# A change to a kernel

A Trainium2 kernel in raw Bass. Each change is traced through the code before it is run; then its result is given, and at the end why.

## The inputs

The reference program's inputs, by name, type and shape:

~~~text
x: float32 [4, 256, 256]
ctx_2048: float32 [4, 64, 256]
itok_BxS_0_1023: int32 [4, 256]
L0_xattn_ln_w: float32 [256]
L0_xattn_ln_b: float32 [256]
L0_xattn_wq: float32 [2048, 256]
L0_xattn_wq_scale: float32 []
L0_xattn_q_in_scale: float32 [256]
L0_xattn_wqx: float32 [2048, 256]
L0_xattn_wqx_scale: float32 []
L0_xattn_qx_in_scale: float32 [256]
L0_xattn_wk: float32 [1024, 256]
L0_xattn_wk_scale: float32 []
L0_xattn_k_in_scale: float32 [256]
L0_xattn_wv: float32 [1024, 256]
L0_xattn_wv_scale: float32 []
L0_xattn_v_in_scale: float32 [256]
L0_xattn_w_kv_x: float32 [2048, 256]
L0_xattn_qln_w: float32 [128]
L0_xattn_qln_b: float32 [128]
L0_xattn_kln_w: float32 [128]
L0_xattn_kln_b: float32 [128]
L0_xattn_qxln_w: float32 [128]
L0_xattn_qxln_b: float32 [128]
L0_xattn_kxln_w: float32 [128]
L0_xattn_kxln_b: float32 [128]
L0_xattn_wproj: float32 [256, 4096]
L0_xattn_proj_w_scale: float32 []
L0_xattn_proj_in_scale: float32 []
L0_xattn_proj_smooth: float32 [4096]
L0_ffn_gate_weight: float32 [32, 256]
L0_ffn_gate_up_proj: float32 [32, 192, 256]
L0_ffn_down_proj: float32 [32, 256, 96]
L0_ffn_similarity: float32 [32, 32]
L1_xattn_W_kvc: float32 [256, 64]
L1_xattn_W_dq: float32 [256, 96]
L1_xattn_W_uq: float32 [96, 2048]
L1_xattn_W_qr: float32 [96, 1024]
L1_xattn_W_uk: float32 [64, 2048]
L1_xattn_W_kr: float32 [64, 64]
L1_xattn_W_uv: float32 [64, 2048]
L1_xattn_W_o: float32 [2048, 256]
L1_ffn_wq_gate: int32 [704, 256]
L1_ffn_s_gate: float32 [704]
L1_ffn_wq_up: int32 [704, 256]
L1_ffn_s_up: float32 [704]
L1_ffn_wq_down: int32 [256, 704]
L1_ffn_s_down: float32 [256]
~~~

## The kernel

This version passes the check below. Parts that the changes do not touch are left out, as marked.

~~~python
from contextlib import ExitStack
import concourse.bass as bass
from concourse import mybir
import numpy as np
ALU = mybir.AluOpType
ACT = mybir.ActivationFunctionType
F32 = mybir.dt.float32
FR = mybir.dt.float32r
BF = mybir.dt.bfloat16
U16 = mybir.dt.uint16
U32 = mybir.dt.uint32
I32 = mybir.dt.int32
X = mybir.AxisListType.X
PE, AC, DV, PO, SP = "pe", "ac", "dv", "po", "sp"
EPS = 1e-5
NEG = 1e30
class Queues:
# ... lines 18 to 22 left out
    def fresh(self, name):
        self.made += 1
        return self.ctx.enter_context(self.nc.semaphore(f"{name}{self.made}"))
    def do(self, e, fns, waits=()):
        if e not in self.sem or self.n[e] >= self.LIMIT:
            self.sem[e], self.n[e] = self.fresh(f"s_{e}_"), 0
        self.n[e] += 1
        self.q[e].append(("run", tuple(w for w in waits if w), fns if isinstance(fns, list) else [fns], self.sem[e], 1))
        return (self.sem[e], self.n[e])
    def dma(self, e, pairs, waits=()):
        s = self.fresh("d_")
        for i, (o, a) in enumerate(pairs):
            self.q[e].append(("dma", tuple(w for w in waits if w) if i == 0 else (), (o, a), s, 16))
        return (s, 16 * len(pairs))
    def wait(self, e, waits):
        self.q[e].append(("wait", tuple(waits), None, None, 0))
    def play(self, e, eng):
        seen = {}
        for kind, waits, what, s, inc in self.q[e]:
            for ws, wv in waits:
                if seen.get(ws.name, 0) < wv:
                    eng.wait_ge(ws, wv)
# ... lines 45 to 49 left out
            elif kind == "dma":
                eng.dma_start(what[0], what[1]).then_inc(s, inc)
class Ring:
    def __init__(self, n):
        self.n, self.at, self.users = n, 0, [[] for _ in range(n)]
    def take(self):
        i = self.at % self.n
        self.at += 1
        w, self.users[i] = self.users[i], []
        return i, w
    def free(self, i, *tokens):
        self.users[i] += tokens
def program(nc, A, out, stages=4):
    ctx = ExitStack()
    Q = Queues(nc, ctx)
    do = Q.do
    def bcast(ap, shape):
        return ap.to_broadcast(shape) if hasattr(ap, "to_broadcast") else ap.broadcast_to(shape)
    with ctx:
        def sb(name, shape, dt, c=ctx):
            return c.enter_context(nc.sbuf_tensor(name, shape, dt))
        PS = ctx.enter_context(nc.psum_tensor("PS", [128, 8, 512], F32))
        banks = Ring(8)
        xt = sb("xt", [128, 8, 256], F32)
        idf = sb("idf", [128, 128], F32)
        ctxT = sb("ctxT", [128, 2, 256], F32)
        st = sb("st", [128, 8, 6], F32)
        mv = sb("mv", [128, 8, 2], F32)
        rs = sb("rs", [128, 8], F32)
        xn = sb("xn", [128, 8, 256], F32)
        t_x = Q.dma(SP, [(xt[:], A["x"].rearrange("(c p) d -> p c d", p=128))])
        t_id = Q.dma(AC, [(idf[:], A["idf"])])
        t_ctx = Q.dma(AC, [(ctxT[:], A["ctxT"].rearrange("(k p) t -> p k t", p=128))])
        ve = sb("ve", [128, 8], F32)
        nt = sb("nt", [128, 84], F32)
        def newton(y, v, n, t):
            t = do(DV, lambda e: e.tensor_tensor(n, y, y, ALU.mult), [t])
            t = do(DV, lambda e: e.tensor_tensor(n, n, v, ALU.mult), [t])
            t = do(DV, lambda e: e.tensor_scalar(n, n, -0.5, 1.5, ALU.mult, ALU.add), [t])
            return do(DV, lambda e: e.tensor_tensor(y, y, n, ALU.mult), [t])
        def layernorm(src, ready, dst, free=()):
# ... lines 91 to 95 left out
            t = do(DV, lambda e: e.tensor_scalar(ve[:, :], mv[:, :, 1], EPS, None, ALU.add), [t_mv])
            t = do(AC, lambda e: e.activation(rs[:, :], ve[:, :], ACT.Sqrt), [t])
            t = do(DV, lambda e: e.reciprocal(rs[:, :], rs[:, :]), [t])
            t = newton(rs[:, :], ve[:, :], nt[:, 0:8], t)
            return [do(DV, lambda e, c=c: e.tensor_scalar(dst[:, c, :], src[:, c, :], mv[:, c, 0:1], rs[:, c:c + 1],
                                                          ALU.subtract, ALU.mult), [t]) for c in range(8)]
        def turn(src, t_src, evac):
            for k in range(2):
                for h in range(2):
                    b, w = banks.take()
                    t = do(PE, [lambda e, b=b, c=c, k=k: e.transpose(PS[:, b, (c % 4) * 128:(c % 4 + 1) * 128],
                                                                    src[:, c, k * 128:(k + 1) * 128], idf[:, :])
                                for c in range(4 * h, 4 * h + 4)], [*w, *t_src[4 * h:4 * h + 4], t_id])
                    banks.free(b, evac(k, h, b, t))
        c0 = ExitStack()
        with c0:
            vec = sb("vec", [128, 12], F32, c0)
            ln8 = sb("ln8", [128, 8], F32, c0)
            smo = sb("smo", [128, 32], F32, c0)
# ... lines 115 to 120 stand in the diff
            t_h0 = layernorm(xt, t_x, xn)
            t_hn = layernorm(xn, t_h0[-1], xn)
            t_iv = do(DV, lambda e: e.reciprocal(ivec[:].rearrange("p a b -> p (a b)"), vec[:, 4:12]), [t_vec])
            t_is = do(DV, lambda e: e.reciprocal(ismo[:, :], smo[:, :]), [t_vec])
            t_sp = do(DV, lambda e: e.tensor_tensor(sproj[:], sca[:, 4:5], sca[:, 5:6], ALU.mult), [t_vec])
            t_l8 = [do(DV, lambda e, j=j: e.tensor_scalar(ln8[:, j:j + 2], ln8[:, j:j + 2], float(128 ** -0.5), None, ALU.mult),
                       [t_vec]) for j in (0, 4)]
            t_ln = []
            cq = ExitStack()
            lnT = sb("lnT", [128, 2, 1024], F32, cq)
            def ev_ln(k, h, b, t):
                t = do(AC, lambda e: e.activation(lnT[:, k, h * 512:(h + 1) * 512], PS[:, b, :], ACT.Identity,
                                                  bias=vec[:, 2 + k:3 + k], scale=vec[:, k:k + 1]), [t, t_vec])
                t_ln.append(t)
                return t
            turn(xn, t_hn, ev_ln)
            def quant(y, tmpF, tmpT, dst, t_y, free):
                t = do(DV, lambda e: e.tensor_scalar(y, y, 448.0, -448.0, ALU.min, ALU.max), [*t_y])
                t = do(DV, lambda e: e.tensor_scalar(tmpF.bitcast(U16), y.bitcast(U16), 0x7F80, 0x0040,
                                                     ALU.bitwise_and, ALU.bitwise_or), [t, *free])
                t = do(DV, lambda e: e.tensor_scalar(tmpF, tmpF, 1.5 * 2.0 ** -6, None, ALU.max), [t])
                t = do(DV, lambda e: e.scalar_tensor_tensor(tmpT, tmpF, float(2 ** 20), y, ALU.mult, ALU.add), [t])
                return do(DV, lambda e: e.scalar_tensor_tensor(dst, tmpF, -float(2 ** 20), tmpT, ALU.mult, ALU.add), [t])
            t_xq = []
            with cq:
                yb = sb("yb0", [128, 2048], BF, cq)
                fb = sb("fb0", [128, 2048], BF, cq)
                tb = sb("tb0", [128, 2048], F32, cq)
                rb = sb("rb0", [128, 2048], F32, cq)
                nivec = sb("nivec", [128, 4, 2], F32, cq)
                t_niv = do(DV, lambda e: e.tensor_scalar(nivec[:], ivec[:], -1.0, None, ALU.mult), [t_iv])
                t_prev = []
                for i in range(4):
                    ts = []
                    for k in range(2):
                        q_, s_ = tb[:, k * 1024:(k + 1) * 1024], vec[:, 4 + 2 * i + k:5 + 2 * i + k]
                        r_ = rb[:, k * 1024:(k + 1) * 1024]
                        t = do(DV, lambda e, i=i, k=k, q_=q_: e.tensor_scalar(
                            q_, lnT[:, k, :], ivec[:, i, k:k + 1], None, ALU.mult), [t_iv, *t_ln, *t_prev])
                        t = do(DV, lambda e, k=k, q_=q_, s_=s_, r_=r_: e.scalar_tensor_tensor(
                            r_, q_, s_, lnT[:, k, :], ALU.mult, ALU.subtract), [t, *t_prev])
                        ts.append(do(DV, lambda e, i=i, k=k, q_=q_, r_=r_: e.scalar_tensor_tensor(
                            yb[:, k * 1024:(k + 1) * 1024], r_, nivec[:, i, k:k + 1], q_, ALU.mult, ALU.add), [t, t_niv]))
# ... lines 164 to 423 stand in the diff
                i, w = smr.take()
                b, bw = banks.take()
# ... lines 426 to 502 stand in the diff
                tx = do(DV, lambda e, b=b: e.scalar_tensor_tensor(xv, PS[:, b, :], sproj[:, 0:1], xv, ALU.mult, ALU.add),
# ... lines 504 to 561 stand in the diff
        def split(src, hi, lo, ready, users, eh=AC, el=DV):
            if eh == AC:
                th = do(AC, lambda e: e.activation(hi, src, ACT.Copy), [*ready, *users])
            else:
                th = do(eh, lambda e: e.tensor_copy(hi, src), [*ready, *users])
            tl = do(el, lambda e: e.tensor_tensor(lo, src, hi.bitcast(F32), ALU.subtract), [*ready, th, *users])
            return [th, tl]
        def split_turn(t_src, hi, lo, toks):
            def ev(k, h, b, t):
                ts = split(PS[:, b, :], hi[:, k, h * 512:(h + 1) * 512], lo[:, k, h * 512:(h + 1) * 512], [t], [])
                toks.extend(ts)
                return ts[1]
            turn(xn, t_src, ev)
        def gated(c, xh, xl, tx, ntile, tile, gate, t_extra, name):
            r4 = Ring(4)
            sg = [sb(f"{name}sg{i}", [128, 512], F32, c) for i in range(2)]
            hf = [sb(f"{name}hf{i}", [128, 512], F32, c) for i in range(2)]
            hh = [sb(f"{name}hh{i}", [128, 512], FR, c) for i in range(2)]
            hl = [sb(f"{name}hl{i}", [128, 512], FR, c) for i in range(2)]
# ... lines 581 to 583 left out
            def down(last):
                j, h, i, t_h, W, tw, release = pend.pop(0)
                fns = []
# ... lines 587 to 597 left out
            for j in range(ntile):
                W, tw, rel = tile(j)
                for h in range(2):
                    cols = slice(h * 512, (h + 1) * 512)
                    bs = []
                    for gu in range(2):
                        b, w = r4.take()
                        fns = []
# ... lines 606 to 622 left out
        with c1:
            if stages > 1:
                fence([*end, (Q.sem[PO], Q.n[PO])] if Q.n.get(PO) else end)
# ... lines 626 to 704 left out
                t_wt = do(DV, lambda e: e.tensor_tensor(v8[:], v8[:], up(s8[:], 8), ALU.mult), [t, ti])
# ... lines 706 to 1032 left out
        Q.wait(SP, [t_out])
# ... lines 1034 to 1049 left out
def layout(v):
# ... lines 1051 to 1056 left out
    L = "L0_xattn_"
# ... lines 1058 to 1064 left out
    o["sca"] = f(np.tile(np.stack([g[L + n].reshape(()) for n in (
        "wq_scale", "wqx_scale", "wk_scale", "wv_scale", "proj_w_scale", "proj_in_scale")])[None], (128, 1)))
# ... lines 1067 to 1119 left out
    A = {n: nc.dram_tensor(f"in_{n}", a.shape, mybir.dt.from_np(a.dtype), kind="ExternalInput").ap()
         for n, a in arrays.items()}
# ... lines 1122 to 1125 left out
~~~

## The check

Each version is built for the chip and then run in the instruction-level simulator with its race detector on. The run must end, and the outputs must be finite and agree with the reference within bounds. A version can fail by a data race, a semaphore race, a deadlock, NaN or inf, wrong values, a read of memory that it has not written, or a refusal by the build. The simulator fills memory that was never written with NaN and refuses most reads of bytes that still belong to an earlier tile.

## Change 1, to the kernel above

~~~diff
--- before.py
+++ after.py
@@ -115,6 +115,12 @@
             sca = sb("sca", [128, 6], F32, c0)
             t_vec = Q.dma(AC, [(vec[:], A["vec"]), (ln8[:], A["ln8"]), (smo[:], A["smo"]), (sca[:], A["sca"])])
             xq = [sb(f"xq{i}", [128, 2, 1024], FR, c0) for i in range(4)]
+            NWS = 3
+            wst = [sb(f"wst{i}", [128, 2, 256], F32, c0) for i in range(NWS)]
+            WH = sb("WH", [128, 2, 1536], FR, c0)
+            WL = sb("WL", [128, 2, 1536], FR, c0)
+            PH = sb("PH", [128, 8, 256], FR, c0)
+            PL = sb("PL", [128, 8, 256], FR, c0)
             ivec = sb("ivec", [128, 4, 2], F32, c0)
             ismo = sb("ismo", [128, 32], F32, c0)
             sproj = sb("sproj", [128, 1], F32, c0)
@@ -164,260 +170,259 @@
                     t = quant(yb[:, :], fb[:, :], tb[:, :], xq[i][:].rearrange("p k t -> p (k t)"), ts, t_prev)
                     t_prev = [t]
                     t_xq.append(t)
-            wst = [sb(f"wst{i}", [128, 2, 256], F32, c0) for i in range(2)]
-            wring = Ring(2)
-            WH = sb("WH", [128, 2, 1536], FR, c0)
-            WL = sb("WL", [128, 2, 1536], FR, c0)
-            w_users = []
-            PH = sb("PH", [128, 8, 256], FR, c0)
-            PL = sb("PL", [128, 8, 256], FR, c0)
+            wring = Ring(NWS)
+            w_users = [[] for _ in range(6)]
             p_users = []
-            KV = sb("KV", [128, 2, 256], F32, c0)
-            kv_users = []
+            def pieces(src, hi, lo, users, scale=None):
+                i, w = wring.take()
+                t = Q.dma(SP, [(wst[i][:], src)], w)
+                if scale is not None:
+                    for k in range(2):
+                        ts = do(PO, lambda e, i=i, k=k: e.tensor_scalar(
+                            wst[i][:, k, :], wst[i][:, k, :], scale[:, k:k + 1], None, ALU.mult), [t, t_vec])
+                    t = ts
+                th = do(PO, lambda e, i=i: e.tensor_scalar(hi, wst[i][:], 1.0, None, ALU.mult), [t, *users])
+                tl = do(PO, lambda e, i=i: e.tensor_tensor(lo, wst[i][:], hi.bitcast(F32), ALU.subtract), [th, *users])
+                wring.free(i, tl)
+                return tl
             def load_w(gp):
                 toks = []
-                users = list(w_users)
-                w_users.clear()
                 for j in range(6):
-                    i, w = wring.take()
-                    s = (0, 0, 1, 1, 2, 3)[j]
-                    td = Q.dma(SP, [(wst[i][:], A["wall"][gp, :, :, j * 256:(j + 1) * 256])], w + t_xq[-1:])
-                    t = None
-                    for k in range(2):
-                        t = do(PO, lambda e, i=i, k=k, s=s: e.tensor_scalar(
-                            wst[i][:, k, :], wst[i][:, k, :], vec[:, 4 + 2 * s + k:5 + 2 * s + k], None, ALU.mult), [td, t_vec])
-                    th = do(PO, lambda e, i=i, j=j: e.tensor_copy(WH[:, :, j * 256:(j + 1) * 256], wst[i][:]), [t, *users])
-                    tl = do(PO, lambda e, i=i, j=j: e.tensor_tensor(
-                        WL[:, :, j * 256:(j + 1) * 256], wst[i][:], WH[:, :, j * 256:(j + 1) * 256].bitcast(F32),
-                        ALU.subtract), [th, *users])
-                    wring.free(i, tl)
-                    toks.append(tl)
+                    s, o = (0, 0, 1, 1, 2, 3)[j], slice(j * 256, (j + 1) * 256)
+                    toks.append(pieces(A["wall"][gp, :, :, o], WH[:, :, o], WL[:, :, o], w_users[j], vec[:, 4 + 2 * s:6 + 2 * s]))
+                    w_users[j] = []
                 return toks
             def load_p(gp):
-                toks = []
-                users = list(p_users)
+                toks = [pieces(A["wproj"][gp, :, 2 * j:2 * j + 2, :], PH[:, 2 * j:2 * j + 2, :], PL[:, 2 * j:2 * j + 2, :],
+                               list(p_users)) for j in range(4)]
                 p_users.clear()
-                for j in range(4):
-                    i, w = wring.take()
-                    td = Q.dma(SP, [(wst[i][:], A["wproj"][gp, :, 2 * j:2 * j + 2, :])], w + t_xq[-1:])
-                    th = do(PO, lambda e, i=i, j=j: e.tensor_copy(PH[:, 2 * j:2 * j + 2, :], wst[i][:]), [td, *users])
-                    tl = do(PO, lambda e, i=i, j=j: e.tensor_tensor(
-                        PL[:, 2 * j:2 * j + 2, :], wst[i][:], PH[:, 2 * j:2 * j + 2, :].bitcast(F32), ALU.subtract),
-                        [th, *users])
-                    wring.free(i, tl)
-                    toks.append(tl)
                 return toks
-            raw = sb("raw", [128, 8, 1280], F32, c0)
-            raws = Ring(8)
-            vr = sb("vr", [128, 10, 256], F32, c0)
-            vrs = Ring(10)
-            kraw = xn[:, 6:8, :]
-            vx = sb("vx", [64, 4, 256], F32, c0)
-            st6 = sb("st6", [128, 24, 6], F32, c0)
-            mv2 = [sb(f"mv2{i}", [128, 84, 2], F32, c0) for i in range(2)]
-            rs2 = sb("rs2", [128, 84], F32, c0)
             qT = [sb(f"qT{i}", [128, 4, 256], F32, c0) for i in range(2)]
             qxT = [sb(f"qxT{i}", [128, 4, 256], F32, c0) for i in range(2)]
             kT = [sb(f"kT{i}", [128, 2, 256], F32, c0) for i in range(2)]
+            NP_ = 5
+            P = [sb(f"P{i}", [128, 2, 256], F32, c0) for i in range(NP_)]
+            cat = sb("cat", [128, 8, 256], FR, c0)
+            raw = sb("raw", [128, 4, 1280], F32, c0)
+            raws = Ring(4)
+            vr = sb("vr", [128, 8, 256], F32, c0)
+            vrs = Ring(8)
+            kraw = sb("kraw", [128, 2, 256], F32, c0)
+            vx = sb("vx", [64, 4, 256], F32, c0)
+            st6 = sb("st6", [128, 24, 6], F32, c0)
+            mvq = sb("mvq", [128, 2, 20, 2], F32, c0)
+            rsq = sb("rsq", [128, 2, 20], F32, c0)
+            ntq = sb("ntq", [128, 20], F32, c0)
+            mvk = sb("mvk", [128, 4, 2], F32, c0)
+            rsk = sb("rsk", [128, 4], F32, c0)
             kxT = sb("kxT", [128, 2, 256], F32, c0)
-            P = [sb(f"P{i}", [128, 4, 256], F32, c0) for i in range(2)]
-            PT = [sb(f"PT{i}", [128, 2, 512], F32, c0) for i in range(2)]
-            sm = [sb(f"sm{i}", [128, 3, 8], F32, c0) for i in range(2)]
-            smr, ptr = Ring(2), Ring(2)
+            sm = [sb(f"sm{i}", [128, 3, 8], F32, c0) for i in range(NP_)]
+            smr = Ring(NP_)
+            NPT = 4
+            PT = [sb(f"PT{i}", [128, 2, 256], F32, c0) for i in range(NPT)]
+            ptr = Ring(NPT)
             yT = sb("yT", [128, 8, 256], BF, c0)
-            yr = Ring(1)
             yt = xn[:, 0:4, :].rearrange("p a b -> p (a b)")
             yF = xn[:, 4:6, :].rearrange("p a b -> p (a b)").bitcast(BF)
-            cat = sb("cat", [128, 8, 256], FR, c0)
             state = {}
-            slot, vslot, t_raw, t_st = {}, {}, {}, {}
-            def P1(gp, c):
-                r, rw = raws.take()
-                slot[gp, c] = r
-                rv, vw = vrs.take()
-                vslot[gp, c] = rv
+            slot, vslot, t_st = {}, {}, {}
+            SEG = [[(0, 0, 512, 0)], [(1, 512, 512, 0)], [(2, 1024, 256, 0), (3, 1280, 256, 256)]]
+            def P1(gp, c, j):
+                if j == 0:
+                    slot[gp, c], state["rw", gp, c] = raws.take()
+                    vslot[gp, c], state["vw", gp, c] = vrs.take()
+                r, rv = slot[gp, c], vslot[gp, c]
+                rw, vw = state["rw", gp, c], state["vw", gp, c]
                 tw = state["w", gp]
                 tc = slice(c * 128, (c + 1) * 128)
-                segs = [[(0, 0, 512, 0)], [(1, 512, 512, 0)], [(2, 1024, 256, 0), (3, 1280, 256, 256)]]
-                toks = []
-                for seg in segs:
-                    b, w = banks.take()
-                    fns = []
-                    for s, w0, n, o in seg:
-                        for k in range(2):
-                            for i, W in enumerate((WH, WL)):
-                                fns.append(lambda e, s=s, k=k, W=W, w0=w0, n=n, o=o, b=b, i=i: e.matmul(
-                                    PS[:, b, o:o + n], xq[s][:, k, tc], W[:, k, w0:w0 + n],
-                                    start=(k == 0 and i == 0), stop=(k == 1 and i == 1)))
-                    t = do(PE, fns, [*w, *t_xq, *tw])
-                    ev = [do(AC, lambda e, s=s, w0=w0, n=n, o=o, b=b: e.activation(
-                        vr[:, rv, :] if s == 3 else raw[:, r, w0:w0 + n], PS[:, b, o:o + n], ACT.Copy,
-                        scale=sca[:, s:s + 1]), [t, *(vw if s == 3 else rw), t_vec])
-                        for s, w0, n, o in seg]
-                    banks.free(b, *ev)
-                    toks += ev
-                w_users.append(t)
-                t_raw[gp, c] = toks[3]
-                mvb = mv2[gp % 2]
-                for h in range(10):
-                    ts = do(DV, lambda e, h=h: e.bn_stats(st6[:, c % 2 * 10 + h, :], raw[:, r, h * 128:(h + 1) * 128]),
-                            [toks[-2], state.get(("st", c % 2))])
-                for h in range(10):
-                    ta = do(DV, lambda e, h=h: e.bn_aggr(mvb[:, c * 10 + h, :], st6[:, c % 2 * 10 + h, :]), [ts])
-                state["st", c % 2] = ta
-                t_st[gp, c] = ta
+                b, w = banks.take()
+                fns = []
+                for s, w0, n, o in SEG[j]:
+                    for k in range(2):
+                        for i, W in enumerate((WH, WL)):
+                            fns.append(lambda e, s=s, k=k, W=W, w0=w0, n=n, o=o, b=b, i=i: e.matmul(
+                                PS[:, b, o:o + n], xq[s][:, k, tc], W[:, k, w0:w0 + n],
+                                start=(k == 0 and i == 0), stop=(k == 1 and i == 1)))
+                t = do(PE, fns, [*w, *[t_xq[s] for s, _, _, _ in SEG[j]], tw[2 * j], tw[2 * j + 1]])
+                ev = [do(AC, lambda e, s=s, w0=w0, n=n, o=o, b=b: e.activation(
+                    vr[:, rv, :] if s == 3 else raw[:, r, w0:w0 + n], PS[:, b, o:o + n], ACT.Copy,
+                    scale=sca[:, s:s + 1]), [t, *(vw if s == 3 else rw), t_vec])
+                    for s, w0, n, o in SEG[j]]
+                banks.free(b, *ev)
+                w_users[2 * j] = [t]
+                w_users[2 * j + 1] = [t]
+                if j == 2:
+                    state["v", gp, c] = ev[1]
+                state["ev", gp, c, j] = ev[0]
+            def ST(gp, c, j):
+                r = slot[gp, c]
+                par = (gp * 4 + c // 2) % 2
+                o = c % 2 * 10
+                hs = (range(0, 4), range(4, 8), range(8, 10))[j]
+                for h in hs:
+                    ts = do(DV, lambda e, h=h: e.bn_stats(st6[:, o + h, :], raw[:, r, h * 128:(h + 1) * 128]),
+                            [state["ev", gp, c, j], state.get(("st", o, j))])
+                for h in hs:
+                    ta = do(DV, lambda e, h=h: e.bn_aggr(mvq[:, par, o + h, :], st6[:, o + h, :]),
+                            [ts, state.get(("nm", gp * 4 + c // 2 - 2))])
+                state["st", o, j] = ta
+                t_st[gp, c, j] = ta
+            def rsqrt(v, y, n, ready, eng):
+                t = do(DV, lambda e: e.tensor_scalar(v, v, EPS, None, ALU.add), ready)
+                t = do(DV, lambda e: e.tensor_scalar(y.bitcast(I32), v.bitcast(I32), 1, None, ALU.logical_shift_right), [t])
+                t = do(DV, lambda e: e.tensor_scalar(y.bitcast(I32), y.bitcast(I32), -1.0, float(0x5F3759DF), ALU.mult, ALU.add), [t])
+                for _ in range(3):
+                    t = do(eng, lambda e: e.tensor_tensor(n, y, y, ALU.mult), [t])
+                    t = do(eng, lambda e: e.tensor_tensor(n, n, v, ALU.mult), [t])
+                    t = do(eng, lambda e: e.tensor_scalar(n, n, -0.5, 1.5, ALU.mult, ALU.add), [t])
+                    t = do(eng, lambda e: e.tensor_tensor(y, y, n, ALU.mult), [t])
+                return t
+            def NM(s):
+                gp, bb = s // 4, s % 4
+                par = s % 2
+                ready = [t_st[gp, c, j] for c in (2 * bb, 2 * bb + 1) for j in range(3)]
+                t = rsqrt(mvq[:, par, :, 1], rsq[:, par, :], ntq[:, :], ready, PO)
+                for ci in range(2):
+                    for h in range(10):
+                        v = raw[:, slot[gp, 2 * bb + ci], h * 128:(h + 1) * 128]
+                        tn = do(PO, lambda e, v=v, ci=ci, h=h: e.tensor_scalar(
+                            v, v, mvq[:, par, ci * 10 + h, 0:1], rsq[:, par, ci * 10 + h:ci * 10 + h + 1],
+                            ALU.subtract, ALU.mult), [t])
+                        state["nmh", s, ci, h] = tn
+                state["nm", s] = tn
             def KX(gp):
-                td = Q.dma(SP, [(KV[:], A["wkvx"][gp, :, :, 0:256])], kv_users + t_xq[-1:])
+                i, w = wring.take()
+                td = Q.dma(SP, [(wst[i][:], A["wkvx"][gp, :, :, 0:256])], w)
                 b, w = banks.take()
                 t = do(PE, [lambda e, c=c, k=k, b=b: e.matmul(
-                    PS[:, b, c * 256:(c + 1) * 256], ctxT[:, k, c * 128:(c + 1) * 128], KV[:, k, :],
+                    PS[:, b, c * 256:(c + 1) * 256], ctxT[:, k, c * 128:(c + 1) * 128], wst[i][:, k, :],
                     start=(k == 0), stop=(k == 1)) for c in range(2) for k in range(2)], [*w, td, t_ctx])
-                kv_users[:] = [t]
-                tk = do(AC, lambda e, b=b: e.activation(kraw.rearrange("p a b -> p (a b)"), PS[:, b, :], ACT.Copy),
-                        [t, *state.get("kraw", t_xq[-1:])])
-                banks.free(b, tk)
-                mvb = mv2[gp % 2]
+                wring.free(i, t)
+                state["kx", gp] = do(AC, lambda e, b=b: e.activation(kraw[:].rearrange("p a b -> p (a b)"), PS[:, b, :], ACT.Copy),
+                                     [t, *state.get("kraw", [])])
+                banks.free(b, state["kx", gp])
+            def KS(gp):
                 for i in range(4):
-                    ts = do(DV, lambda e, i=i: e.bn_stats(st6[:, 20 + i, :], kraw[:, i // 2, (i % 2) * 128:(i % 2 + 1) * 128]), [tk, state.get("st2")])
+                    ts = do(DV, lambda e, i=i: e.bn_stats(st6[:, 20 + i, :], kraw[:, i // 2, (i % 2) * 128:(i % 2 + 1) * 128]),
+                            [state["kx", gp], state.get("st2")])
                 for i in range(4):
-                    ta = do(DV, lambda e, i=i: e.bn_aggr(mvb[:, 80 + i, :], st6[:, 20 + i, :]), [ts])
-                state["kxs", gp] = state["st2"] = ta
+                    ta = do(DV, lambda e, i=i: e.bn_aggr(mvk[:, i, :], st6[:, 20 + i, :]), [ts, state.get("kn")])
+                state["st2"] = ta
+                t = rsqrt(mvk[:, :, 1], rsk[:, :], ntq[:, 0:4], [ta], PO)
+                for i in range(4):
+                    v = kraw[:, i // 2, (i % 2) * 128:(i % 2 + 1) * 128]
+                    t2 = do(PO, lambda e, v=v, i=i: e.tensor_scalar(v, v, mvk[:, i, 0:1], rsk[:, i:i + 1],
+                                                                   ALU.subtract, ALU.mult), [t])
+                state["kn"] = t2
+            def KT(gp):
+                b, w = banks.take()
+                tp = do(PE, [lambda e, b=b, i=i: e.transpose(
+                    PS[:, b, (i % 2) * 256 + (i // 2) * 128:(i % 2) * 256 + (i // 2) * 128 + 128],
+                    kraw[:, i // 2, (i % 2) * 128:(i % 2 + 1) * 128], idf[:, :]) for i in range(4)], [*w, state["kn"], t_id])
+                state["kraw"] = [tp]
+                te = do(AC, lambda e, b=b: e.activation(kxT[:].rearrange("p a b -> p (a b)"), PS[:, b, :], ACT.Identity,
+                                                        scale=ln8[:, 6:7], bias=ln8[:, 7:8]),
+                        [tp, *state.get(("kxu", gp - 1), [])])
+                banks.free(b, te)
+                state["kxT", gp] = te
             def VX(gp):
-                td = Q.dma(SP, [(KV[:], A["wkvx"][gp, :, :, 256:512])], kv_users)
+                i, w = wring.take()
+                td = Q.dma(SP, [(wst[i][:], A["wkvx"][gp, :, :, 256:512])], w)
                 tv = []
                 for j in range(2):
                     b, w = banks.take()
-                    t = do(PE, [lambda e, i=i, k=k, b=b: e.matmul(
-                        PS[0:64, b, (i % 2) * 256:(i % 2 + 1) * 256], ctxT[:, k, i * 64:(i + 1) * 64], KV[:, k, :],
-                        start=(k == 0), stop=(k == 1)) for i in (2 * j, 2 * j + 1) for k in range(2)], [*w, td])
+                    t = do(PE, [lambda e, q=q, k=k, b=b: e.matmul(
+                        PS[0:64, b, (q % 2) * 256:(q % 2 + 1) * 256], ctxT[:, k, q * 64:(q + 1) * 64], wst[i][:, k, :],
+                        start=(k == 0), stop=(k == 1)) for q in (2 * j, 2 * j + 1) for k in range(2)], [*w, td])
                     tv.append(do(AC, lambda e, b=b, j=j: e.activation(
                         vx[:, 2 * j:2 * j + 2, :].rearrange("p a b -> p (a b)"), PS[0:64, b, :], ACT.Copy),
                         [t, *state.get(("vxu", gp - 1), [])]))
                     banks.free(b, tv[-1])
-                kv_users[:] = [t]
+                wring.free(i, t)
                 state["vx", gp] = tv
-            def SQ(gp):
-                m, r = mv2[gp % 2], rs2
-                v = m[:, :, 1]
-                t = do(DV, lambda e: e.tensor_scalar(v, v, EPS, None, ALU.add),
-                       [t_st[gp, 7], state["kxs", gp]])
-                t = do(AC, lambda e: e.activation(r[:, :], v, ACT.Sqrt), [t, state.get("rsu")])
-                t = do(DV, lambda e: e.reciprocal(r[:, :], r[:, :]), [t])
-                state["rs", gp] = newton(r[:, :], v, nt[:, :], t)
-            def KT(gp):
-                m, r, z = mv2[gp % 2], rs2, kxT
-                t = None
-                for i in range(4):
-                    v = kraw[:, i // 2, (i % 2) * 128:(i % 2 + 1) * 128]
-                    t = do(DV, lambda e, v=v, i=i: e.tensor_scalar(v, v, m[:, 80 + i, 0:1], r[:, 80 + i:81 + i],
-                                                                   ALU.subtract, ALU.mult), [state["rs", gp]])
+            def P2(s, j):
+                gp, bb = s // 4, s % 4
                 b, w = banks.take()
-                tp = do(PE, [lambda e, b=b, i=i: e.transpose(
-                    PS[:, b, (i % 2) * 256 + (i // 2) * 128:(i % 2) * 256 + (i // 2) * 128 + 128],
-                    kraw[:, i // 2, (i % 2) * 128:(i % 2 + 1) * 128], idf[:, :]) for i in range(4)], [*w, t, t_id])
-                state["kraw"] = [tp]
-                te = do(AC, lambda e, b=b: e.activation(z[:].rearrange("p a b -> p (a b)"), PS[:, b, :], ACT.Identity,
-                                                        scale=ln8[:, 6:7], bias=ln8[:, 7:8]),
-                        [tp, *state.get(("kxu", gp - 1), [])])
+                fns = []
+                for hh in range(2):
+                    for ci in range(2):
+                        fns.append(lambda e, b=b, hh=hh, ci=ci: e.transpose(
+                            PS[:, b, hh * 256 + ci * 128:hh * 256 + ci * 128 + 128],
+                            raw[:, slot[gp, 2 * bb + ci], (2 * j + hh) * 128:(2 * j + hh + 1) * 128], idf[:, :]))
+                tp = do(PE, fns, [*w, *[state["nmh", s, ci, 2 * j + 1] for ci in range(2)], t_id])
+                dst = (qT, qT, qxT, qxT, kT)[j][s % 2]
+                o = (0, 2, 0, 2, 0)[j]
+                v = (0, 0, 4, 4, 2)[j]
+                te = do(AC, lambda e, b=b: e.activation(
+                    dst[:, o:o + 2, :].rearrange("p a b -> p (a b)"), PS[:, b, :], ACT.Identity,
+                    scale=ln8[:, v:v + 1], bias=ln8[:, v + 1:v + 2]), [tp, *t_l8, *state.get(("qu", s - 2), [])])
                 banks.free(b, te)
-                state["kxT", gp] = te
-            def P2(s):
-                gp, bb = s // 4, s % 4
-                m, r = mv2[gp % 2], rs2
-                tn = []
-                for c in (2 * bb, 2 * bb + 1):
-                    for h in range(10):
-                        v = raw[:, slot[gp, c], h * 128:(h + 1) * 128]
-                        t = do(DV, lambda e, v=v, c=c, h=h: e.tensor_scalar(
-                            v, v, m[:, c * 10 + h, 0:1], r[:, c * 10 + h:c * 10 + h + 1], ALU.subtract, ALU.mult),
-                            [state["rs", gp]])
-                    tn.append(t)
-                state["rsu"] = t
-                te = []
-                for j in range(5):
-                    b, w = banks.take()
-                    fns = []
-                    for hh in range(2):
-                        for ci in range(2):
-                            fns.append(lambda e, b=b, hh=hh, ci=ci, j=j: e.transpose(
-                                PS[:, b, hh * 256 + ci * 128:hh * 256 + ci * 128 + 128],
-                                raw[:, slot[gp, 2 * bb + ci], (2 * j + hh) * 128:(2 * j + hh + 1) * 128], idf[:, :]))
-                    tp = do(PE, fns, [*w, *tn])
-                    dst = (qT, qT, qxT, qxT, kT)[j][s % 2]
-                    o = (0, 2, 0, 2, 0)[j]
-                    v = (0, 0, 4, 4, 2)[j]
-                    te.append(do(AC, lambda e, b=b, dst=dst, o=o, v=v: e.activation(
-                        dst[:, o:o + 2, :].rearrange("p a b -> p (a b)"), PS[:, b, :], ACT.Identity,
-                        scale=ln8[:, v:v + 1], bias=ln8[:, v + 1:v + 2]), [tp, *t_l8, *state.get(("qu", s - 2), [])]))
-                    banks.free(b, te[-1])
-                for c in (2 * bb, 2 * bb + 1):
-                    raws.free(slot[gp, c], tp)
-                state["qT", s] = te
-            def a_self(u):
-                s, g = u
-                gp, bb = s // 4, s % 4
+                state["qT", s, j] = te
+                if j == P2ORDER[-1]:
+                    for c in (2 * bb, 2 * bb + 1):
+                        raws.free(slot[gp, c], tp)
+            P2ORDER = (4, 0, 1, 2, 3)
+            def scores(u):
+                s, h = u
+                g = h // 2
                 q_, k_ = qT[s % 2], kT[s % 2]
                 i, w = smr.take()
-                te = []
-                for h in range(2):
-                    b, bw = banks.take()
-                    t = do(PE, [lambda e, b=b, h=h, c=c: e.matmul(
-                        PS[:, b, c * 256:(c + 1) * 256], q_[:, 2 * g + h, c * 128:(c + 1) * 128], k_[:, g, :],
-                        start=True, stop=True) for c in range(2)], [*bw, *state["qT", s]])
-                    tm = do(DV, lambda e, b=b, h=h: e.tensor_reduce(
-                        sm[i][:, 0, 2 * h:2 * h + 2], PS[:, b, :].rearrange("p (c t) -> p c t", c=2), X, ALU.max,
-                        negate=True), [t, *w])
-                    for c in range(2):
-                        x_ = do(AC, lambda e, b=b, h=h, c=c: e.activation(
-                            P[i][:, 2 * h + c, :], PS[:, b, c * 256:(c + 1) * 256], ACT.Exp,
-                            bias=sm[i][:, 0, 2 * h + c:2 * h + c + 1], accum_out=sm[i][:, 1, 2 * h + c:2 * h + c + 1]), [tm, *w])
-                    te.append(x_)
-                    banks.free(b, x_)
+                b, bw = banks.take()
+                t = do(PE, [lambda e, b=b, c=c: e.matmul(
+                    PS[:, b, c * 256:(c + 1) * 256], q_[:, h, c * 128:(c + 1) * 128], k_[:, g, :],
+                    start=True, stop=True) for c in range(2)], [*bw, state["qT", s, h // 2], state["qT", s, 4]])
+                tm = do(DV, lambda e, b=b: e.tensor_reduce(
+                    sm[i][:, 0, 0:2], PS[:, b, :].rearrange("p (c t) -> p c t", c=2), X, ALU.max, negate=True), [t, *w])
+                for c in range(2):
+                    tx = do(AC, lambda e, b=b, c=c: e.activation(
+                        P[i][:, c, :], PS[:, b, c * 256:(c + 1) * 256], ACT.Exp,
+                        bias=sm[i][:, 0, c:c + 1], accum_out=sm[i][:, 1, c:c + 1]), [tm, *w])
+                banks.free(b, tx)
                 state.setdefault(("qu", s), []).append(t)
-                tr = do(DV, lambda e: e.reciprocal(sm[i][:, 2, 0:4], sm[i][:, 1, 0:4]), te)
-                for j in range(4):
-                    tn = do(DV, lambda e, j=j: e.tensor_scalar(P[i][:, j, :], P[i][:, j, :], sm[i][:, 2, j:j + 1], None,
+                return i, tx
+            def norm(u, st_):
+                i, tx = st_
+                tr = do(DV, lambda e: e.reciprocal(sm[i][:, 2, 0:2], sm[i][:, 1, 0:2]), [tx])
+                for j in range(2):
+                    tn = do(PO, lambda e, j=j: e.tensor_scalar(P[i][:, j, :], P[i][:, j, :], sm[i][:, 2, j:j + 1], None,
                                                                ALU.mult), [tr])
                 return i, tn
-            def b_self(u, st_):
+            def turn_p(u, st_):
+                s, h = u
                 i, tn = st_
                 z, zw = ptr.take()
-                te = []
-                for tc in range(2):
-                    b, bw = banks.take()
-                    t = do(PE, [lambda e, b=b, j=j, tc=tc: e.transpose(
-                        PS[:, b, j * 128:(j + 1) * 128], P[i][:, j, tc * 128:(tc + 1) * 128], idf[:, :])
-                        for j in range(4)], [*bw, tn])
-                    if tc:
-                        x_ = do(AC, lambda e, b=b: e.activation(PT[z][:, 1, :], PS[:, b, :], ACT.Copy), [t, *zw])
-                    else:
-                        x_ = do(DV, lambda e, b=b: e.tensor_copy(PT[z][:, 0, :], PS[:, b, :]), [t, *zw])
-                    te.append(x_)
-                    banks.free(b, x_)
+                b, bw = banks.take()
+                t = do(PE, [lambda e, b=b, c=c, tc=tc: e.transpose(
+                    PS[:, b, tc * 256 + c * 128:tc * 256 + c * 128 + 128], P[i][:, c, tc * 128:(tc + 1) * 128], idf[:, :])
+                    for tc in range(2) for c in range(2)], [*bw, tn])
+                dst = PT[z][:].rearrange("p a b -> p (a b)")
+                if h in PTDV:
+                    te = do(DV, lambda e, b=b: e.tensor_copy(dst, PS[:, b, :]), [t, *zw])
+                else:
+                    te = do(AC, lambda e, b=b: e.activation(dst, PS[:, b, :], ACT.Copy), [t, *zw])
+                banks.free(b, te)
                 smr.free(i, t)
                 return z, te
-            def c_self(u, st_):
-                s, g = u
+            def times_v(u, st_):
+                s, h = u
                 gp, bb = s // 4, s % 4
+                g = h // 2
                 z, te = st_
-                y, yw = state["y", s]
                 b, bw = banks.take()
                 t = do(PE, [lambda e, b=b, tc=tc: e.matmul(
-                    PS[:, b, :], vr[:, vslot[gp, 2 * bb + tc], g * 128:(g + 1) * 128], PT[z][:, tc, :],
+                    PS[:, b, 0:256], vr[:, vslot[gp, 2 * bb + tc], g * 128:(g + 1) * 128], PT[z][:, tc, :],
                     start=(tc == 0), stop=(tc == 1)) for tc in range(2)],
-                    [*bw, *te, t_raw[gp, 2 * bb], t_raw[gp, 2 * bb + 1]])
+                    [*bw, te, state["v", gp, 2 * bb], state["v", gp, 2 * bb + 1]])
                 ptr.free(z, t)
-                for h in range(2):
-                    k = 8 * gp + 2 * g + h
-                    x_ = do(AC, lambda e, b=b, h=h, k=k: e.activation(
-                        yT[:, 2 * g + h, :], PS[:, b, h * 256:(h + 1) * 256], ACT.Copy, scale=ismo[:, k:k + 1]),
-                        [t, t_is, *yw])
-                banks.free(b, x_)
-                state.setdefault(("yt", s), []).append(x_)
-                if g == 1:
+                k = 8 * gp + h
+                ty = do(AC, lambda e, b=b: e.activation(
+                    yT[:, h, :], PS[:, b, 0:256], ACT.Copy, scale=ismo[:, k:k + 1]), [t, t_is, state.get(("q8", s - 1, 0))])
+                banks.free(b, ty)
+                state["yt", s, 0] = ty
+                if h == 3:
                     for c in (2 * bb, 2 * bb + 1):
                         vrs.free(vslot[gp, c], t)
-            def a_cross(u):
+            def x_scores(u):
                 s, _ = u
                 gp, bb = s // 4, s % 4
                 q_ = qxT[s % 2]
@@ -426,77 +431,75 @@
                 t = do(PE, [lambda e, b=b, h=h, c=c: e.matmul(
                     PS[:, b, (2 * h + c) * 64:(2 * h + c + 1) * 64], q_[:, h, c * 128:(c + 1) * 128],
                     kxT[:, h // 2, bb * 64:(bb + 1) * 64], start=True, stop=True)
-                    for h in range(4) for c in range(2)], [*bw, *state["qT", s], state["kxT", gp]])
+                    for h in range(4) for c in range(2)], [*bw, state["qT", s, 2], state["qT", s, 3], state["kxT", gp]])
                 state.setdefault(("qu", s), []).append(t)
                 state.setdefault(("kxu", gp), []).append(t)
-                pf = P[i][:].rearrange("p a b -> p (a b)")[:, 0:512]
+                pf = P[i][:].rearrange("p a b -> p (a b)")
                 p3 = pf.rearrange("p (j t) -> p j t", t=64)
                 ps3 = PS[:, b, :].rearrange("p (j t) -> p j t", t=64)
                 tm = do(DV, lambda e: e.tensor_reduce(sm[i][:, 0, :], ps3, X, ALU.max), [t, *w])
                 ts = do(DV, lambda e: e.tensor_tensor(p3, ps3, sm[i][:, 0, :].unsqueeze(2).to_broadcast([128, 8, 64]),
                                                       ALU.subtract), [tm, *w])
                 banks.free(b, ts)
-                tx = do(AC, lambda e: e.activation(pf, pf, ACT.Exp), [ts])
+                return i, do(AC, lambda e: e.activation(pf, pf, ACT.Exp), [ts])
+            def x_norm(u, st_):
+                i, tx = st_
+                p3 = P[i][:].rearrange("p a b -> p (a b)").rearrange("p (j t) -> p j t", t=64)
                 tm = do(DV, lambda e: e.tensor_reduce(sm[i][:, 1, :], p3, X, ALU.add), [tx])
                 tr = do(DV, lambda e: e.reciprocal(sm[i][:, 2, :], sm[i][:, 1, :]), [tm])
-                tn = do(DV, lambda e: e.tensor_tensor(p3, p3, sm[i][:, 2, :].unsqueeze(2).to_broadcast([128, 8, 64]),
-                                                      ALU.mult), [tr])
-                return i, tn
-            def b_cross(u, st_):
+                return i, do(DV, lambda e: e.tensor_tensor(
+                    p3, p3, sm[i][:, 2, :].unsqueeze(2).to_broadcast([128, 8, 64]), ALU.mult), [tr])
+            def x_turn(u, st_):
                 i, tn = st_
-                z, zw = ptr.take()
-                te = []
+                zs = []
                 for g in range(2):
+                    z, zw = ptr.take()
                     b, bw = banks.take()
                     t = do(PE, [lambda e, b=b, j=j, g=g: e.transpose(
-                        PS[0:64, b, j * 128:(j + 1) * 128], P[i][:].rearrange("p a b -> p (a b)")[:, (4 * g + j) * 64:(4 * g + j + 1) * 64],
+                        PS[0:64, b, j * 128:(j + 1) * 128],
+                        P[i][:].rearrange("p a b -> p (a b)")[:, (4 * g + j) * 64:(4 * g + j + 1) * 64],
                         idf[:, :]) for j in range(4)], [*bw, tn])
-                    if g:
-                        x_ = do(AC, lambda e, b=b: e.activation(PT[z][0:64, 1, :], PS[0:64, b, :], ACT.Copy), [t, *zw])
+                    dst = PT[z][0:64].rearrange("p a b -> p (a b)")
+                    if 4 + g in PTDV:
+                        te = do(DV, lambda e, b=b, dst=dst: e.tensor_copy(dst, PS[0:64, b, :]), [t, *zw])
                     else:
-                        x_ = do(DV, lambda e, b=b: e.tensor_copy(PT[z][0:64, 0, :], PS[0:64, b, :]), [t, *zw])
-                    te.append(x_)
-                    banks.free(b, x_)
+                        te = do(AC, lambda e, b=b, dst=dst: e.activation(dst, PS[0:64, b, :], ACT.Copy), [t, *zw])
+                    zs.append((z, te))
+                    banks.free(b, te)
                 smr.free(i, t)
-                return z, te
-            def c_cross(u, st_):
+                return zs
+            def x_times_v(u, zs):
                 s, _ = u
                 gp, bb = s // 4, s % 4
-                z, te = st_
-                y, yw = state["y", s]
-                for g in range(2):
+                for g, (z, te) in enumerate(zs):
                     b, bw = banks.take()
-                    t = do(PE, lambda e, b=b, g=g: e.matmul(
-                        PS[:, b, :], vx[:, bb, g * 128:(g + 1) * 128], PT[z][0:64, g, :], start=True, stop=True),
-                        [*bw, *te, *state["vx", gp]])
+                    t = do(PE, lambda e, b=b, g=g, z=z: e.matmul(
+                        PS[:, b, :], vx[:, bb, g * 128:(g + 1) * 128], PT[z][0:64].rearrange("p a b -> p (a b)"),
+                        start=True, stop=True), [*bw, te, *state["vx", gp]])
+                    ptr.free(z, t)
                     for h in range(2):
                         k = 8 * gp + 4 + 2 * g + h
-                        x_ = do(AC, lambda e, b=b, h=h, k=k, g=g: e.activation(
+                        ty = do(AC, lambda e, b=b, h=h, k=k, g=g: e.activation(
                             yT[:, 4 + 2 * g + h, :], PS[:, b, h * 256:(h + 1) * 256], ACT.Copy, scale=ismo[:, k:k + 1]),
-                            [t, t_is, *yw])
-                    banks.free(b, x_)
-                ptr.free(z, t)
+                            [t, t_is, state.get(("q8", s - 1, 1))])
+                    banks.free(b, ty)
                 state.setdefault(("vxu", gp), []).append(t)
-                state.setdefault(("yt", s), []).append(x_)
-            def QO(s):
-                y, _ = state["y", s]
-                ts = []
-                for a in range(2):
-                    t = quant(yT[:, 4 * a:4 * a + 4, :].rearrange("p a b -> p (a b)"), yF, yt,
-                              cat[:, 4 * a:4 * a + 4, :].rearrange("p a b -> p (a b)"), state["yt", s],
-                              state.get("catu", []) + state.get("yF", t_xq[-1:]))
-                    state["yF"] = [t]
-                    ts.append(t)
-                yr.free(y, t)
-                state["cat", s] = t
+                state["yt", s, 1] = ty
+            PTDV = ()
+            def QO(s, a):
+                state["q8", s, a] = state["yF"] = quant(
+                    yT[:, 4 * a:4 * a + 4, :].rearrange("p a b -> p (a b)"), yF, yt,
+                    cat[:, 4 * a:4 * a + 4, :].rearrange("p a b -> p (a b)"), [state["yt", s, a]],
+                    [state.get("catu"), state.get("yF")])
             def OP(s):
                 gp, bb = s // 4, s % 4
                 b, w = banks.take()
                 t = do(PE, [lambda e, b=b, c=c, j=j, W=W: e.matmul(
                     PS[:, b, c * 256:(c + 1) * 256], cat[:, j, c * 128:(c + 1) * 128], W[:, j, :],
                     start=(j == 0 and W is PH), stop=(j == 7 and W is PL))
-                    for c in range(2) for j in range(8) for W in (PH, PL)], [*w, state["cat", s], *state["p", gp]])
-                state["catu"] = [t]
+                    for c in range(2) for j in range(8) for W in (PH, PL)],
+                    [*w, state["q8", s, 0], state["q8", s, 1], *state["p", gp]])
+                state["catu"] = t
                 if bb == 3:
                     p_users.append(t)
                 xv = xt[:, 2 * bb:2 * bb + 2, :].rearrange("p a b -> p (a b)")
@@ -504,58 +507,87 @@
                         [t, t_sp, t_h0[-1]] + state.get(("x", bb), []))
                 banks.free(b, tx)
                 state["x", bb] = [tx]
+            STEPS = 16
             state["w", 0] = load_w(0)
-            state["p", 0] = load_p(0)
             KX(0)
             VX(0)
-            for c in range(8):
-                P1(0, c)
-            SQ(0)
+            state["p", 0] = load_p(0)
+            KS(0)
             KT(0)
-            P2(0)
-            state["w", 1] = load_w(1)
-            pend_a, pend_b = [], []
-            def flow(kind, u):
-                if pend_b:
-                    k_, u_, st_ = pend_b.pop(0)
-                    (c_self if k_ == "s" else c_cross)(u_, st_)
-                if pend_a:
-                    k_, u_, st_ = pend_a.pop(0)
-                    pend_b.append((k_, u_, (b_self if k_ == "s" else b_cross)(u_, st_)))
-                if kind:
-                    pend_a.append((kind, u, (a_self if kind == "s" else a_cross)(u)))
-            for s in range(16):
-                gp, bb = s // 4, s % 4
-                flow("s", (s, 0))
-                if gp < 3:
-                    if bb == 0:
-                        KX(gp + 1)
-                    P1(gp + 1, 2 * bb)
-                flow("s", (s, 1))
-                if bb == 0 and s:
-                    VX(gp)
+            for j in range(3):
+                for c in range(4):
+                    P1(0, c, j)
+                    ST(0, c, j)
+                    if j == 2 and c == 1:
+                        NM(0)
+            NM(1)
+            for j in P2ORDER:
+                P2(0, j)
+            line = []
+            def flow(u):
+                for n in range(len(line) - 1, -1, -1):
+                    u_, k, st_ = line[n]
+                    x = u_[1] == 4
+                    if k == 2:
+                        (x_times_v if x else times_v)(u_, st_)
+                        line.pop(n)
+                    elif k == 1:
+                        line[n] = (u_, 2, (x_turn if x else turn_p)(u_, st_))
+                    else:
+                        line[n] = (u_, 1, (x_norm if x else norm)(u_, st_))
+                if u:
+                    line.insert(0, (u, 0, (x_scores if u[1] == 4 else scores)(u)))
+            def filler(s, k):
+                gp = s // 4
+                if s + 2 < STEPS:
+                    g2, b2 = (s + 2) // 4, (s + 2) % 4
+                    c2_ = (2 * b2, 2 * b2 + 1)
+                    if k == 0:
+                        P1(g2, c2_[0], 0)
+                        P1(g2, c2_[0], 1)
+                    elif k == 1:
+                        P1(g2, c2_[0], 2)
+                        ST(g2, c2_[0], 0)
+                        P1(g2, c2_[1], 0)
+                    elif k == 2:
+                        ST(g2, c2_[0], 1)
+                        ST(g2, c2_[0], 2)
+                        P1(g2, c2_[1], 1)
+                        P1(g2, c2_[1], 2)
+                    elif k == 3:
+                        ST(g2, c2_[1], 0)
+                        ST(g2, c2_[1], 1)
+                        ST(g2, c2_[1], 2)
+                        if b2 == 3 and g2 < 3:
+                            state["w", g2 + 1] = load_w(g2 + 1)
+                        NM(s + 2)
+                if s + 1 < STEPS and k < 5:
+                    P2(s + 1, P2ORDER[k])
+                if s % 4 == 0 and 0 < s < STEPS:
+                    if k == 0:
+                        KX(gp)
+                    elif k == 1:
+                        KS(gp)
+                    elif k == 3:
+                        KT(gp)
+                        VX(gp)
                 if s:
-                    QO(s - 1)
-                if gp < 3:
-                    P1(gp + 1, 2 * bb + 1)
-                if bb == 3 and gp < 3:
-                    if gp < 2:
-                        state["w", gp + 2] = load_w(gp + 2)
-                    SQ(gp + 1)
-                state["y", s] = yr.take()
-                flow("c", (s, 0))
-                if bb == 3 and gp < 3:
-                    KT(gp + 1)
-                if s < 15:
-                    P2(s + 1)
-                if s:
-                    OP(s - 1)
-                if bb == 0 and gp:
-                    state["p", gp] = load_p(gp)
-            flow(None, None)
-            flow(None, None)
-            QO(15)
-            OP(15)
+                    if k == 2:
+                        QO(s - 1, 0)
+                    elif k == 3:
+                        QO(s - 1, 1)
+                    elif k == 4:
+                        OP(s - 1)
+                        if s % 4 == 0 and s < STEPS:
+                            state["p", gp] = load_p(gp)
+            for s in range(STEPS):
+                for k in range(5):
+                    flow((s, k))
+                    filler(s, k)
+            for k in range(5):
+                flow(None)
+                if k >= 2:
+                    filler(STEPS, k)
         def fence(tokens):
             for e in (PE, AC, DV, PO, SP):
                 Q.wait(e, tokens)
~~~

### Trace

1. The diff, hunk by hunk.
- Hunk 1: `wst` (3 slots of 2 KiB), `WH`, `WL`, `PH`, `PL` are allocated before `cq` opens.
- Hunk 2: `pieces` replaces two load bodies and drops the `t_xq[-1:]` waits. `w_users` becomes six lists. `raw` goes to 4 slots, `vr` to 8, `kraw` gets its own buffer, `P` has 5 slots and `PT` 4. `P1` is split by segment, and `ST`, `NM`, `KS`, `rsqrt` are new. Attention runs per head as `scores`, `norm`, `turn_p`, `times_v`.
- Hunk 3: the cross path becomes four stages, and `QO(s, a)` works in halves.
- Hunk 4: `flow` becomes a four-deep line, with `filler(s, k)` between units.

2. Space. Outer tensors: 8192+512+2048+192+64+32+8192+32+336 = 19600 bytes. `c0` before `cq`: 232+32768+6144+24576+16384+164 = 80268, total 99868. `cq` adds 8192+4096+4096+8192+8192+32 = 32800. After `cq`: 20480 (`qT`, `qxT`, `kT`) +10240+8192+20480+8192+2048+4096+1184+2048+480+8192+4096 = 89728. The peak inside `c0` is 189596 bytes, about 185 KiB. The Trainium skill's SBUF page gives about 208 KiB usable, so it fits.

3. Are the dropped `t_xq[-1:]` waits needed? `wst`, `WH`, `WL`, `PH`, `PL` no longer lie over `cq`. Over the 32800 freed bytes lie `qT`, `qxT`, `kT` (0 to 20480), `P` (to 30720) and the start of `cat`. `raw` starts at 38912, with 6112 bytes to spare, and everything written early (`raw`, `vr`, `kraw`, `vx`, `kxT`, `st6`, `mvq`, `rsq`, `ntq`, `mvk`, `rsk`) lies there or later. The first `qT`/`kT` write waits on `tp`, then `nmh`, then all `t_st` with j=2, whose matmul waits `t_xq[2]` and `t_xq[3]`. That is the last use of the `cq` buffers. `P` and `cat` follow `qT`. Closed.

4. Weights. `P1` segment j reads columns 512j to 512j+511, which are pieces 2j and 2j+1, and waits `tw[2 * j], tw[2 * j + 1]`. Each token is `tl`, after `th`. Refill: `load_w(1)` at s=1, k=3 takes `w_users[j]`, set by `P1(0,7,j)` at k=1 and k=2. First use of `state["w",1]` is s=2. `wring` slots 0,1,2 are freed before the next take, and each DMA waits on the PO or PE token. `load_p(1)` comes after `OP(3)` at s=4, k=4, and `OP(4)` reads it at s=5.

5. PO operands. `tensor_scalar(hi, wst[i][:], 1.0, ...)` writes float32r from SBUF, the output dtype that the old copy also wrote. `NM`, `norm` and the `rsqrt` loop touch SBUF only. The skill's GPSIMD page bars PSUM and warns that consecutive Pool instructions are no barrier between cores; each dependent PO step here has its token wait and works on its own partitions.

6. Raw ring of 4. The prologue takes 0 to 3 for chunks 0 to 3. At s=0 chunk 4 takes slot 0: was it freed? `P2(0, j)` runs for all five j in the prologue, and at `P2ORDER[-1]` = 3 both slots are freed. At s=1 chunks 6 and 7 take slots 2 and 3, freed by `P2(1,3)` at s=0, k=4. The same holds up to s=13. The freeing `tp` waits `nmh` for head 7, and the first transpose, j=4, already waited for head 9, so no PO write remains behind it.

7. `vr` ring of 8. Step s+2 reuses the slots of step s-2. `times_v(s-2, 3)` runs three flows later, at flow (s-1, 1), and frees them before filler (s, 0). Closed.

8. Statistics. `mvq` has two parities; `bn_aggr` for step S waits `("nm", S-2)`, which also protects `rsq`, since `rsqrt` starts from `t_st`. `ntq` is shared by `NM` and `KS` with no token between them: can the next write to it overtake? Only PO touches `ntq`, and the PO `tensor_scalar` instructions after each `rsqrt` wait on its last token, so PO has waited for the last read of `ntq` before the next write. All six `t_st` tokens of a step exist before `NM`: for s=0, filler k=1 to 3 makes them; in the prologue `NM(0)` comes after `ST(0,1,2)`.

9. `rsqrt` values. The shift is a raw-bit operation on I32. The second op, `-1.0 ... float(0x5F3759DF)`, runs in fp32 and loses bits below 2^24 relative, a seed error of about 1e-7. The seed error of 3.4 % goes to about 2e-3, 4e-6, then rounding level after three steps. The result near 1.06e9 fits int32. No zero can enter, since EPS is added first.

10. The line. Unit (s,h) enters at flow 5s+h and multiplies by V at 5s+h+3. `yT` halves: `times_v(s-1,3)` is at flow (s,1), `QO(s-1,0)` at filler (s,2), `times_v(s,0)` at flow (s,3) waiting `("q8", s-1, 0)`. `x_times_v(s-1)` is at flow (s,2), `QO(s-1,1)` at filler (s,3). `OP(s-1)` at k=4 waits both. `cat` is guarded by `catu` in the second op of `quant`, and `yF`/`yt` by `state["yF"]`.

11. Last trip. Unit (15,4) is 79 and finishes at flow 82, k=2 of the tail. Fillers (16,2), (16,3), (16,4) give `QO(15,0)`, `QO(15,1)`, `OP(15)`; the other branches are shut by `STEPS`.

12. `P`/`sm` ring: a slot is freed two flows after its take and reused at five. `PT`: the takes are 1,1,1,1,2 per five flows. The second take of `x_turn` reuses head 1's slot, freed two flows earlier. `qT[(s+1)%2]` waits `("qu", s-1)`, complete after flow (s-1,4). Closed.

13. Cross context. For gp=1, `KX` is at s=4 k=0, `KS` k=1, `KT` and `VX` k=3. `kxT` waits `("kxu",0)`; `vx` waits `("vxu",0)`, whose last entry is made at flow (4,2). `x_scores(4)` at flow (4,4) finds the new `kxT`. `kraw` waits the former transpose.

14. Layout. `turn_p` puts block (c,tc) at `tc * 256 + c * 128`, and `PT[z][:, tc, :]` then holds 256 queries. The output is 256 columns, stored at `yT[:, h, :]` with scale index `8 * gp + h`, equal to the old 2g+h. The cross order 2h+c survives as 4g+j.

15. Late binding of lambdas: `slot` and `vslot` keys (gp,c) are never rewritten. `i` in `KX` and `VX` is not rebound, because `VX` loops over `q`. `x_turn` binds `dst`, `x_times_v` binds `z` and `g`. Closed.

16. Deadlock: every wait uses a token made earlier in build order, and the queues keep that order, so no cycle exists. Each bank is freed in the function that takes it, and its single freeing token follows the other reads. The definition of `end` and the value of `LIMIT` are left out; the fence adds the last PO token, which covers the longer PO work.

17. Forecast: no fault was found. The riskiest new access is the early write to `raw` while `cq` buffers are still in use. The allocation order closes it by putting `P = [...]` and `cat = sb("cat", ...)` ahead of `raw`. A remaining doubt is the builder's view of the integer ops and of the float32r output on PO.

Verdict before the run: it passes the check (chance of passing: 86 in 100).

### Result

The version passed the check.

## Why change 1 passed

A near version failed with a data race:

~~~text
RaceCondition: Single-core race (core 0)
WRITE(lnT) without proper synchronization with prior op READ(wst0) which is Pool instruction #9, but this WRITE is only synchronized with Pool instructions through #4.
Prior Instruction I-10192 :  PL TensorTensor wait:S[s_po_9]>=3 out=[dt.float32r@WL_set:[[3072, 128], [1536, 2], [1, 256]]] in=[dt.float32@wst0_set:[[512, 128], [1, 512]], dt.float32@WH_set:[[3072, 128], [1536, 2], [1, 256]]] op=AluOpType.subtract  update:S[s_po_9]++1
[cut]
~~~

From that version to this one:

~~~diff
--- before.py
+++ after.py
@@ -116,4 +116,6 @@
             t_vec = Q.dma(AC, [(vec[:], A["vec"]), (ln8[:], A["ln8"]), (smo[:], A["smo"]), (sca[:], A["sca"])])
             xq = [sb(f"xq{i}", [128, 2, 1024], FR, c0) for i in range(4)]
+            NWS = 3
+            wst = [sb(f"wst{i}", [128, 2, 256], F32, c0) for i in range(NWS)]
             WH = sb("WH", [128, 2, 1536], FR, c0)
             WL = sb("WL", [128, 2, 1536], FR, c0)
@@ -169,6 +171,4 @@
                     t_prev = [t]
                     t_xq.append(t)
-            NWS = 3
-            wst = [sb(f"wst{i}", [128, 2, 256], F32, c0) for i in range(NWS)]
             wring = Ring(NWS)
             w_users = [[] for _ in range(6)]
@@ -198,4 +198,10 @@
                 p_users.clear()
                 return toks
+            qT = [sb(f"qT{i}", [128, 4, 256], F32, c0) for i in range(2)]
+            qxT = [sb(f"qxT{i}", [128, 4, 256], F32, c0) for i in range(2)]
+            kT = [sb(f"kT{i}", [128, 2, 256], F32, c0) for i in range(2)]
+            NP_ = 5
+            P = [sb(f"P{i}", [128, 2, 256], F32, c0) for i in range(NP_)]
+            cat = sb("cat", [128, 8, 256], FR, c0)
             raw = sb("raw", [128, 4, 1280], F32, c0)
             raws = Ring(4)
@@ -210,10 +216,5 @@
             mvk = sb("mvk", [128, 4, 2], F32, c0)
             rsk = sb("rsk", [128, 4], F32, c0)
-            qT = [sb(f"qT{i}", [128, 4, 256], F32, c0) for i in range(2)]
-            qxT = [sb(f"qxT{i}", [128, 4, 256], F32, c0) for i in range(2)]
-            kT = [sb(f"kT{i}", [128, 2, 256], F32, c0) for i in range(2)]
             kxT = sb("kxT", [128, 2, 256], F32, c0)
-            NP_ = 5
-            P = [sb(f"P{i}", [128, 2, 256], F32, c0) for i in range(NP_)]
             sm = [sb(f"sm{i}", [128, 3, 8], F32, c0) for i in range(NP_)]
             smr = Ring(NP_)
@@ -224,5 +225,4 @@
             yt = xn[:, 0:4, :].rearrange("p a b -> p (a b)")
             yF = xn[:, 4:6, :].rearrange("p a b -> p (a b)").bitcast(BF)
-            cat = sb("cat", [128, 8, 256], FR, c0)
             state = {}
             slot, vslot, t_st = {}, {}, {}
~~~

The easiest place to break is memory reuse after `cq` closes. `pieces` no longer waits on `t_xq[-1:]`: its SP load waits only on `w`, empty for the first three takes. Its Pool work can therefore run while LayerNorm and quantisation still use `lnT`.

The near version allocated `wst` after `cq`, so `wst0` took the bytes where `lnT` begins. Its message pairs `WRITE(lnT)` with `READ(wst0)`, a Pool `subtract` that waits for `S[s_po_9]>=3`. That fits the `tl` of the first piece (two scalings, `th`, then `tl`). The rule comes from the message: accesses by two engines to shared bytes, at least one of them a write, need an ordering, whatever the tensors are called. Here `wst = [...]` stands in `c0` before `cq` opens, beside `WH`, `WL`, `PH` and `PL`, so no staging byte is shared.

The second move covers `raw`. Of the `t_xq` tokens, `P1` segment 0 waits only on `t_xq[0]`, while later `quant` passes still use `cq` memory. `qT`, `qxT`, `kT`, `P` and `cat` now fill 38912 bytes, more than the 32800 of `cq`, before `raw` begins. The first `qT`/`kT` writes follow `t_st` of segment 2, hence `t_xq[2]` and `t_xq[3]`. Whether `raw` in its old place would also race is not run.

On a chip. No chip run of this version is shown, and a pass in the simulator leaves that open.

The trace in hindsight. The forecast was right. Step 3 decided it: it placed `wst` and the weight buffers outside `cq`, and put `raw` 6112 bytes beyond its end.

Step 9 is false in "a seed error of about 1e-7". Near 1e9, fp32 integers are 64 to 128 apart; tens of units over 2^23 give up to about 1e-5 in the seed, which the three Newton steps remove.

Step 16 is false in "its single freeing token": `banks.free(b, *ev)` gives two tokens for segment 2 of `P1`.

The pass settles step 17's doubt about integer operations and float32r output on Pool for build and simulator. `end` and `LIMIT` stay unseen.

To carry over. When a load drops its wait on the last user of a closed scope, list which later buffers land on that scope's bytes. Check that each is either allocated outside it or first written after the scope's last access.
